# A change to a kernel

A Trainium2 kernel in raw Bass for eight cores. Each change is traced through the code before it is run; then its result is given, and at the end why.

## The inputs

From the reference program:

~~~python
kernel_name = 'mk_seq_preln_d1_jaxref_r8_187753'
_drawn_inputs = setup_inputs
def setup_inputs(seed: int=0):
    np.random.seed(seed)
    _w = jnp.asarray
    def _L0_attn_setup():
        import jax, jax.numpy as jnp
        import numpy as np
        N, L, D_IN, H, HD, D_OUT = (4, 256, 128, 16, 64, 128)
        DIM = H * HD
        key = jax.random.key(seed)
        ks = jax.random.split(key, 5)
        s_in = 1.0 / np.sqrt(D_IN)
        s_d = 1.0 / np.sqrt(DIM)
        return {'data': jax.random.normal(ks[0], (N, L, D_IN), jnp.float32), 'W_qkv': jax.random.uniform(ks[1], (D_IN, 3 * DIM), jnp.float32, -s_in, s_in), 'b_qkv': jax.random.uniform(ks[2], (3 * DIM,), jnp.float32, -s_in, s_in), 'W_out': jax.random.uniform(ks[3], (DIM, D_OUT), jnp.float32, -s_d, s_d), 'b_out': jax.random.uniform(ks[4], (D_OUT,), jnp.float32, -s_d, s_d)}
    _L0_attn_in = _L0_attn_setup()
    def _L0_ffn_setup():
        import jax, jax.numpy as jnp
        import numpy as np
        E = 8
        H = 128
        M = 256
        K = 2
        SE = 1
        BSZ, SEQ = (2, 128)
        W_SCALE = 0.02
        key = jax.random.key(seed)
        ks = jax.random.split(key, 9)
        return {'x': jax.random.normal(ks[0], (BSZ, SEQ, H), jnp.float32), 'gate_w': jax.random.normal(ks[1], (E, H), jnp.float32) * W_SCALE, 'beta': jnp.zeros((E,), jnp.float32), 'gate_proj_w': jax.random.normal(ks[2], (E, H, M), jnp.float32) * W_SCALE, 'up_proj_w': jax.random.normal(ks[3], (E, H, M), jnp.float32) * W_SCALE, 'down_proj_w': jax.random.normal(ks[4], (E, M, H), jnp.float32) * W_SCALE, 'shared_gate_w': jax.random.normal(ks[5], (SE, H, M), jnp.float32) * W_SCALE, 'shared_up_w': jax.random.normal(ks[6], (SE, H, M), jnp.float32) * W_SCALE, 'shared_down_w': jax.random.normal(ks[7], (SE, M, H), jnp.float32) * W_SCALE}
    _L0_ffn_in = _L0_ffn_setup()
    _d = {'L0_attn_data': _L0_attn_in['data'], 'L0_attn_W_qkv': _L0_attn_in['W_qkv'], 'L0_attn_b_qkv': _L0_attn_in['b_qkv'], 'L0_attn_W_out': _L0_attn_in['W_out'], 'L0_attn_b_out': _L0_attn_in['b_out'], 'L0_ffn_gate_w': _L0_ffn_in['gate_w'], 'L0_ffn_beta': _L0_ffn_in['beta'], 'L0_ffn_gate_proj_w': _L0_ffn_in['gate_proj_w'], 'L0_ffn_up_proj_w': _L0_ffn_in['up_proj_w'], 'L0_ffn_down_proj_w': _L0_ffn_in['down_proj_w'], 'L0_ffn_shared_gate_w': _L0_ffn_in['shared_gate_w'], 'L0_ffn_shared_up_w': _L0_ffn_in['shared_up_w'], 'L0_ffn_shared_down_w': _L0_ffn_in['shared_down_w']}
    _x0 = _d['L0_attn_data']
    _d['L0_attn_data'] = jax.random.normal(jax.random.fold_in(jax.random.key(seed), 1), (8, 512, 128), dtype=_x0.dtype)
    del _x0
    return _d
def setup_inputs(seed=0):
    import zlib
    import numpy as np
    out = dict(_drawn_inputs(seed))
    spreads = {'L0_ffn_beta': (0.0, 0.8)}
    factors = {'L0_attn_W_qkv': 3.154,
     'L0_attn_b_out': 3.063,
     'L0_ffn_gate_w': 8.0,
     'L0_ffn_gate_proj_w': 8.0,
     'L0_ffn_up_proj_w': 8.0,
     'L0_ffn_down_proj_w': 8.0,
     'L0_ffn_shared_gate_w': 6.906,
     'L0_ffn_shared_up_w': 6.82,
     'L0_ffn_shared_down_w': 6.831}
    for name, (base, spread) in spreads.items():
        noise = np.random.default_rng([zlib.crc32(name.encode()), seed]).standard_normal(out[name].shape)
        drawn = base * np.exp(spread * noise) if base else spread * noise
        out[name] = jnp.asarray(drawn.astype(out[name].dtype))
    for name, factor in factors.items():
        out[name] = (out[name] * factor).astype(out[name].dtype)
    return out
~~~

## The kernel

This version passes the check below. Parts that the changes do not touch are left out, as marked.

~~~python
from contextlib import ExitStack
import numpy as np
import concourse.bacc as bacc
import concourse.mybir as mybir
from concourse.bass_utils import run_bass_kernel_spmd
F32, F32R, F16, U32 = mybir.dt.float32, mybir.dt.float32r, mybir.dt.float16, mybir.dt.uint32
ALU, ACT, AX = mybir.AluOpType, mybir.ActivationFunctionType, mybir.AxisListType
NCORES = 8
P = 128
L = 512
D = 128
HD = 64
NPAIR = 8
DIM = 2 * HD * NPAIR
KT = L // P
NE, M = 8, 256
MT = M // P
NEXP = NE + 1
WE = 2 * M + MT * D
EPS = 1e-5
SCALE = float(HD) ** -0.5
SHIFT = 32.0
VD = 2 * HD + 1
RAW_SLOTS = 5
BIAS_AT = 2 * P
GATE_AT = BIAS_AT + 3 * NPAIR + 1
FIRST_COLS = GATE_AT + 2 * NE
def build_program():
    nc = bacc.Bacc("TRN2", target_bir_lowering=False, num_devices=NCORES)
    def given(name, shape):
        return nc.dram_tensor(name, shape, F32, kind="ExternalInput").ap()
# ... lines 32 to 38 left out
    out_t = nc.dram_tensor("out_t", (D, L), F32, kind="ExternalOutput").ap()
    ctx = ExitStack()
    with ctx:
        def sb(name, shape, dt):
            return ctx.enter_context(nc.sbuf_tensor(name, shape, dt))
        def sem(name):
            return ctx.enter_context(nc.semaphore(name))
        def sems(names):
            return [sem(n) for n in names.split()]
        def bank(name, cols=512):
            return ctx.enter_context(nc.psum_tensor(name, [P, cols], F32))
        def wait(eng, s, n):
            if n > 0:
                eng.wait_ge(s, n)
# ... lines 53 to 66 left out
        q1, q2, k1, k2 = (qk[:, :, :, j] for j in range(4))
        nat = sb("nat", [P, 2, 4, L], F32R)
        oT = sb("oT", [P, 2, L], F32R)
        kept = w_exp[:, NEXP - 3:, :, :].rearrange("p n s w -> p (n s w)")
# ... lines 71 to 83 left out
        first = sb("first_s", [P, FIRST_COLS], F32)
        bias, gate = first[:, BIAS_AT:GATE_AT], first[:, GATE_AT:]
        eps = sb("eps", [P, 1], F32)
        stats = sb("stats", [P, KT, 6], F32)
# ... lines 88 to 95 left out
        both = sb("both", [P, KT, 2, NE], F32)
        c_pad = wv[:, 0, 0:KT * P].rearrange("p (t r) -> p t r", t=KT)
        c_hl = c_pad[:, :, 0:2 * NE].rearrange("p t (s e) -> p t s e", s=2)
        sel16 = sb("sel16", [P, NE], F32)
        h_sp = qk[:, 0].rearrange("p h s q -> p (h s q)").rearrange("p (b s m q) -> p b s m q", b=2, s=2, m=MT)
        sl = e32[:, 0].rearrange("p (m q) -> p m q", m=MT)
        sc = e32[:, 1].rearrange("p (m q) -> p m q", m=MT)
        prob32 = prob[:, :, :, :, :].rearrange("p a b c d -> p (a b c d)").bitcast(F32)
        hf = prob32[:, 0:4 * L].rearrange("p (b m q) -> p b m q", b=2, m=MT)
        o_out = prob32[:, 6 * L:7 * L]
        cT = nat[:, 0, 0]
        sel = nat[:, 0, 1:3].rearrange("r j (e m) -> r (j e) m", m=P)
        o_chan = raw[:, (RAW_SLOTS - 1) * WE:(RAW_SLOTS - 1) * WE + L]
        qk_pair, ox_pair = bank("qk_bank", 2 * L), bank("ox_bank", 2 * L)
        qv_bank, k_bank = qk_pair[:, 0:L], qk_pair[:, L:]
        o_bank, x_bank = ox_pair[:, 0:L], ox_pair[:, L:]
        s_bank = [bank(f"scores{i}", 2 * L) for i in range(2)]
        quarter = [b[:, s * L:(s + 1) * L] for b in s_bank for s in range(2)]
        H = L // 2
        HALF = [slice(j * H, (j + 1) * H) for j in range(2)]
        HT = KT // 2
        LAST = NPAIR - 1
        KEPT = 4
        def o_at(u):
            return xn if u % 2 else o_sb
        def oT_at(u):
            return kept[:, u * 2 * L:(u + 1) * 2 * L].rearrange("p (s q) -> p s q", s=2) if u < KEPT else oT
        s_x = sems("x_in0 x_in1")
        s_xt = sem("xt_in")
        s_wr = sems("raw_qk0_in raw_qk1_in raw_v_in raw_qk_second_in raw_qk_rest_in raw_wo_in")
        s_cst, s_oz, s_sel, s_eps, s_stat, s_mv, s_lv, s_rstd, s_xn = sems("identity o_zeros selectors eps stats mean_var log_var rstd normalised")
        s_tr, s_xh, s_xl, s_x2 = sems("x_transposed x_hi x_lo residual_by_tokens")
        s_whi, s_wsp = sems("w_hi w_split")
        s_v, s_vh, s_vl, s_ones, s_k2 = sems("v_done v_hi v_lo v_ones k2_ones")
        s_q, s_k, s_kf, s_ot, s_y, s_mt = sems("q_done k_done first_copies ot_done y_done mt_done")
        s_mm, s_sm, s_pv, s_exp = sems("max_mm scores_done pv_done exp_done")
        s_qh, s_kh, s_oh, s_mr = sems("q_hi k_hi o_hi mrow")
        s_ql, s_kl, s_ol, s_mx, s_on, s_rec, s_ya, s_pl, s_pd = sems("q_lo k_lo o_lo maxed o_norm o_rec y_acc p_lo p_lo_vector")
        s_put = [sems(f"put_even{h} put_odd{h}") for h in range(2)]
        s_of, s_wo, s_xv, s_ph = sems("ones_first wo_lo x_hi_vector last_p_hi")
        s_mp = sems("m_put0 m_put1")
        s_er = sems(" ".join(f"raw_expert{i}" for i in range(RAW_SLOTS)))
        s_eh, s_el, s_ev = sems("expert_hi expert_lo expert_lo_vector")
        s_gs, s_lg, s_rt, s_sg, s_cz = sems("gate_split logits route_step route_exp c_zeros")
        s_rw, s_ct, s_cx = sems("router_weights c_transposed c_by_expert")
        s_oc, s_osp = sems("o_by_channels o_split")
        m_cb = sem("c_bcast")
        m_g, m_u, m_silu, m_sc, m_h, m_hh, m_hl, m_hv, m_dn = sems("g_done u_done silu scaled h_done h_hi h_lo h_lo_vector down_done")
        m_end = sem("last_down_done")
        s_o, s_out = sems("out_done out_put")
        PUT = 4 * 16
        def put_count(u):
            return PUT * ((u + 1) // 2)
        def split3(pe, out_ap, sta_hi, sta_lo, mov_hi, mov_lo, start=True, stop=True):
            pe.matmul(out_ap, sta_hi, mov_hi, start=start, stop=False)
            pe.matmul(out_ap, sta_hi, mov_lo, start=False, stop=False)
            return pe.matmul(out_ap, sta_lo, mov_hi, start=False, stop=stop)
        x2_bank = (qv_bank, quarter[3])
        xT_bank = (o_bank, quarter[1], quarter[1], o_bank)
        def ln_tiles(g):
            for i in range(HT):
                t = (g % 2) * HT + i
                yield t, (xn[:, t, :] if g < 2 else x2_bank[g % 2][:, i * D:(i + 1) * D])
        def ln_stats(dve, g):
            for t, src in ln_tiles(g):
                dve.bn_stats(stats[:, t, :], src).then_inc(s_stat, 1)
        def ln_aggr(dve, g):
            dve.wait_ge(s_stat, HT * (g + 1))
            for t, _ in ln_tiles(g):
                dve.bn_aggr(mv[:, t, :], stats[:, t, :]).then_inc(s_mv, 1)
        def ln_rstd(act, g):
            ts = slice((g % 2) * HT, (g % 2 + 1) * HT)
            act.wait_ge(s_mv, HT * (g + 1))
            act.activation(logvar[:, ts], mv[:, ts, 1], ACT.Ln, bias=eps[:, 0:1]).then_inc(s_lv, 1)
            act.wait_ge(s_lv, g + 1)
            act.activation(rstd[:, ts], logvar[:, ts], ACT.Exp, scale=-0.5).then_inc(s_rstd, 1)
        def ln_norm(dve, g):
            dve.wait_ge(s_rstd, g + 1)
            for t, src in ln_tiles(g):
                dve.tensor_scalar(xn[:, t, :], src, mv[:, t, 0:1], rstd[:, t:t + 1],
                                  ALU.subtract, ALU.mult).then_inc(s_xn, 1)
        def ln_transpose(pe, g):
            for i, (t, _) in enumerate(ln_tiles(g)):
                pe.wait_ge(s_xn, HT * g + i + 1)
                last = pe.transpose(xT_bank[g][:, i * P:(i + 1) * P], xn[:, t, :], ident[:, :])
            last.then_inc(s_tr, 1)
        def xT_high(act, g):
            act.wait_ge(s_tr, g + 1)
            act.activation(xT_hi[:, HALF[g % 2]], xT_bank[g][:, 0:H], ACT.Copy).then_inc(s_xh, 1)
        def xT_high_vector(dve):
            dve.wait_ge(s_tr, 4)
            dve.tensor_copy(xT_hi[:, HALF[1]], xT_bank[3][:, 0:H]).then_inc(s_xv, 1)
        def xT_low(dve, g):
            dve.wait_ge(s_xv, 1) if g == 3 else dve.wait_ge(s_xh, g + 1)
            dve.tensor_tensor(xT_lo[:, HALF[g % 2]], xT_bank[g][:, 0:H],
                              xT_hi[:, HALF[g % 2]].bitcast(F32), ALU.subtract).then_inc(s_xl, 1)
        FIRST, SECOND = 2, 4
        w_parts = [(wqk[:, 0, :, 0, :], wqk[:, 0, :, 1, :], first[:, 0:BIAS_AT].rearrange("p (s d) -> p s d", s=2)),
# ... lines 194 to 197 left out
                   (wo[:, :, 0, :], wo[:, :, 1, :], raw_wo)]
        def weight_hi(act, n):
            hi, _, src = w_parts[n]
            act.wait_ge(s_wr[n], 16)
            act.activation(hi, src, ACT.Copy).then_inc(s_whi, 1)
        def weight_lo(eng, n):
            hi, lo, src = w_parts[n]
            eng.wait_ge(s_whi, n + 1)
            eng.tensor_tensor(lo, src, hi.bitcast(F32), ALU.subtract).then_inc(s_wsp, 1)
        def wo_low(pool, j):
            hi, lo, src = w_parts[5]
            pool.wait_ge(s_whi, 6)
            rs = slice(j * NPAIR // 2, (j + 1) * NPAIR // 2)
            pool.tensor_tensor(lo[:, rs], src[:, rs], hi[:, rs].bitcast(F32), ALU.subtract).then_inc(s_wo, 1)
        def expert_hi(act, n):
            act.wait_ge(s_er[n % RAW_SLOTS], 16 * (n // RAW_SLOTS + 1))
            act.activation(w_exp[:, n, 0], raw_exp[n % RAW_SLOTS], ACT.Copy).then_inc(s_eh, 1)
        def expert_lo(eng, n, part=slice(0, WE)):
            eng.wait_ge(s_eh, n + 1)
            return eng.tensor_tensor(w_exp[:, n, 1, part], raw_exp[n % RAW_SLOTS][:, part],
                                     w_exp[:, n, 0, part].bitcast(F32), ALU.subtract)
        def load_expert(sp, n):
            if n < RAW_SLOTS - 1:
                sp.wait_ge(s_wsp, 4 if n == 0 else 5)
            elif n < RAW_SLOTS:
                sp.wait_ge(s_wo, 2)
            else:
                sp.wait_ge(s_el, n - RAW_SLOTS + 1)
            sp.dma_start(raw_exp[n % RAW_SLOTS], exp_in[n]).then_inc(s_er[n % RAW_SLOTS], 16)
        VCHUNKS, VH, VT = 8, 4, 2
        def v_chunk(i):
            heads, tiles = (i // 2) * VH, (i % 2) * VT
            return slice(heads, heads + VH), slice(tiles, tiles + VT)
        def v_bank(i):
            return (o_bank, x_bank)[i] if i < 2 else x_bank
        def v_bank4(i):
            return v_bank(i)[:, :].rearrange("p (t h d) -> p t h d", t=VT, d=HD)
        def v_at(i, part):
            hs, ts = v_chunk(i)
            return v_hl[:, ts, hs, (slice(0, HD), slice(HD + 1, VD))[part]]
        def max_pair(u, j):
            if u == 0:
                return (s_bank[0], s_bank[1], qk_pair, qk_pair)[j]
            return ox_pair if j == 0 or (j == 2 and u < LAST) else qk_pair
        def mt_at(u, h=0):
            if u == 0:
                return (quarter[2][0:1, :], qv_bank[0:HD + 1, :])[h]
            return k_bank[0:2 * KT, 0:P]
        def piece(i):
            return i // 2, i % 2
        LOW_VECTOR = [4 * LAST - 1, 4 * LAST, 4 * LAST + 3]
        def wait_low(eng, n):
            if n in LOW_VECTOR:
                eng.wait_ge(s_pd, LOW_VECTOR.index(n) + 1)
            else:
                eng.wait_ge(s_pl, n + 1 - sum(m < n for m in LOW_VECTOR))
        tail_o_bank = (o_bank, k_bank, o_bank, quarter[1])
        tail_ot_bank = (quarter[0], k_bank)
        def keep_warm(pe, bank, times):
            for _ in range(times):
                pe.transpose(bank[:, 0:P], ident[:, :], ident[:, :])
        def qk_bank(u, s):
            return (o_bank, x_bank)[s] if u == 1 else (qv_bank, k_bank)[s]
        def pe_qk(pe, u):
            pe.wait_ge(s_wsp, u + 1 if u < FIRST else 4 if u < SECOND else 5)
            for s in range(2):
                w = wqk[:, u, s]
                if s == 1 and u > 1:
                    pe.wait_ge(s_mr, u + 1)
                split3(pe, qk_bank(u, s), w[:, 0], w[:, 1], xT_hi, xT_lo).then_inc((s_q, s_k)[s], 1)
        def pe_v(pe, i):
            hs, ts = v_chunk(i)
            cols = slice(hs.start * HD, hs.stop * HD)
            for j in range(VT):
                t = slice((ts.start + j) * P, (ts.start + j + 1) * P)
                last = split3(pe, v_bank(i)[:, j * VH * HD:(j + 1) * VH * HD], xT_hi[:, t], xT_lo[:, t],
                              wv[:, 0, cols], wv[:, 1, cols])
            last.then_inc(s_v, 1)
        def pe_max_first(pe, h, j):
            hs = slice(h * HD, (h + 1) * HD)
            for i in range(2):
                t = 2 * j + i
                pe.matmul(max_pair(0, 2 * h + j)[:, i * L:(i + 1) * L], nat[hs, 0, 0, t * P:(t + 1) * P], nat[hs, 0, 2, :],
                          start=True, stop=True).then_inc(s_mm, 1)
        def pe_max(pe, u, j):
            for h in range(2):
                hs = slice(h * HD, (h + 1) * HD)
                pe.matmul(max_pair(u, j)[:, h * L:(h + 1) * L], nat[hs, u % 2, 0, j * P:(j + 1) * P], nat[hs, u % 2, 2, :],
                          start=True, stop=True).then_inc(s_mm, 1)
        def pe_mt_first(pe, h):
            for t in range(KT):
                last = pe.transpose(mt_at(0, h)[:, t * P:(t + 1) * P], o_sb[:, t, 0:(1, HD + 1)[h]], ident[:, :])
            last.then_inc(s_mt, 1)
        def pe_mt(pe, u):
            pe.wait_ge(s_mx, 4 * u + 4)
            pe.transpose(mt_at(u), mx[:, :, :], ident[:, :]).then_inc(s_mt, 1)
        def scores_first_at(i):
            h, half = piece(i)
            return h, slice(h * HD, (h + 1) * HD), half, [s_bank[i % 2][:, j * L:(j + 1) * L] for j in range(2)]
        def pe_scores_first(pe, i):
            h, hs, half, dst = scores_first_at(i)
            wait(pe, s_exp, i - 1)
            for j in range(2):
                ts = slice((2 * half + j) * P, (2 * half + j + 1) * P)
                split3(pe, dst[j], nat[hs, 0, 2, ts], nat[hs, 0, 3, ts], nat[hs, 0, 0, :], nat[hs, 0, 1, :], stop=False)
        def pe_shift_first(pe, i):
            h, hs, half, dst = scores_first_at(i)
            pe.wait_ge(s_mr, h + 1)
            for j in range(2):
                last = pe.matmul(dst[j], ones_first[hs, :], m_first[hs, :], start=False, stop=True)
            last.then_inc(s_sm, 1)
        def pe_scores(pe, u, i):
# ... lines 310 to 313 left out
            R = HD + 1
            tiles, qs = (range(HT * half, HT * (half + 1)), slice(0, L)) if u < LAST else (range(KT), HALF[half])
            for at, t in enumerate(tiles):
                ts = slice(t * P, (t + 1) * P)
# ... lines 318 to 322 left out
        def pe_pv(pe, u, h, qs, bank=o_bank, first=0):
            for q in qs:
                dst = bank[:, (q - first) * (HD + 1):(q - first + 1) * (HD + 1)]
                for t in range(KT):
                    hi = prob[:, 0, h, t, q * P:(q + 1) * P]
                    lo = prob[:, 1, h, t, q * P:(q + 1) * P]
                    v = v_hl[:, t, 2 * u + h, :]
                    pe.matmul(dst, hi, v[:, 0:HD + 1], start=(t == 0), stop=False)
                    pe.matmul(dst[:, 0:HD], hi, v[:, HD + 1:], start=False, stop=False)
                    last = pe.matmul(dst, lo, v[:, 0:HD + 1], start=False, stop=(t == KT - 1))
            return last
        def pe_pv_first(pe, u, h):
            for i in range(2):
                wait_low(pe, 4 * u + 2 * h + i)
            if h == 0:
                pe.wait_ge(s_vl, 2 * (u // 2) + 2)
            if (u, h) != (LAST - 1, 1):
                wait(pe, s_on, 2 * u + h)
        def ot_bank(u):
            return x_bank if u < LAST - 2 else qv_bank
        def pe_ot(pe, u):
            pe.wait_ge(s_on, 2 * u + 2)
            for t in range(KT):
                last = pe.transpose(ot_bank(u)[:, t * P:(t + 1) * P], o_at(u)[:, t, :], ident[:, :])
            last.then_inc(s_ot, 1)
        def pe_y(pe, u):
            pe.wait_ge(s_ol, u + 1)
            o = oT_at(u)
            last = split3(pe, x_bank[:, :], wo[:, u, 0], wo[:, u, 1], o[:, 0], o[:, 1], start=(u == KEPT), stop=(u == LAST - 1))
            if u >= KEPT:
                last.then_inc(s_y, 1)
        def pe_unit_first(pe):
            pe_qk(pe, 0)
            keep_warm(pe, quarter[3], 5)
            pe.wait_ge(s_qh, 1)
            pe.wait_ge(s_kh, 1)
            pe_max_first(pe, 0, 0)
            pe_max_first(pe, 0, 1)
            pe_qk(pe, 1)
            pe.wait_ge(s_mx, 2)
            pe_mt_first(pe, 0)
            pe.wait_ge(s_ql, 1)
            pe.wait_ge(s_kf, 1)
            pe_max_first(pe, 1, 0)
            pe.wait_ge(s_kl, 1)
            pe.wait_ge(s_of, 3)
            pe_scores_first(pe, 0)
            pe_shift_first(pe, 0)
            pe.wait_ge(s_mx, 3)
            pe_max_first(pe, 1, 1)
            pe.wait_ge(s_qh, 2)
            pe.wait_ge(s_kh, 2)
            pe.wait_ge(s_kf, 3)
            pe_max(pe, 1, 0)
            pe_scores_first(pe, 1)
            pe_shift_first(pe, 1)
            pe.wait_ge(s_mx, 4)
            pe_mt_first(pe, 1)
            pe.wait_ge(s_mx, 5)
            pe_max(pe, 1, 2)
            pe_scores_first(pe, 2)
            pe.wait_ge(s_mr, 2)
            pe_max(pe, 1, 1)
            pe_shift_first(pe, 2)
            pe.wait_ge(s_wsp, 3)
            pe.wait_ge(s_mx, 6)
            pe_v(pe, 0)
            pe_v(pe, 1)
            pe.wait_ge(s_mx, 7)
            pe_max(pe, 1, 3)
            pe_scores_first(pe, 3)
            pe_shift_first(pe, 3)
            pe_mt(pe, 1)
            pe_qk(pe, 2)
            pe.wait_ge(s_vl, 2)
            pe_v(pe, 2)
            pe.wait_ge(s_ones, 1)
            pe_pv_first(pe, 0, 0)
            pe_pv(pe, 0, 0, range(KT)).then_inc(s_pv, 1)
            pe.wait_ge(s_k2, 1)
            pe_scores(pe, 1, 0)
        def pe_max_early(pe, u, v):
            pe.wait_ge(s_qh, v + 1)
            pe.wait_ge(s_kh, v + 1)
            pe.wait_ge(s_on, 2 * u - 1)
            if u == 1:
                pe.wait_ge(s_vl, 3)
            else:
                pe.wait_ge(s_ol, u - 1)
            pe_max(pe, v, 0)
        def pe_max_second(pe, v):
            pe.wait_ge(s_ql, v + 1)
            pe.wait_ge(s_kl, v + 1)
            pe_max(pe, v, 1)
        def pe_max_late(pe, u, v):
            pe.wait_ge(s_on, 2 * u)
            pe_max(pe, v, 2)
            pe.wait_ge(s_mx, 4 * v + 2)
            pe_max(pe, v, 3)
# ... lines 422 to 464 left out
        def pe_tail_pv(pe, h, j):
            n = 2 * h + j
            wait_low(pe, 4 * LAST + n)
            pe.wait_ge(s_on, 2 * LAST - 1 + n)
            pe_pv(pe, LAST, h, range(j * HT, (j + 1) * HT), tail_o_bank[n], j * HT).then_inc(s_pv, 1)
# ... lines 470 to 484 left out
        def pe_tail_ot(pe, j):
            pe.wait_ge(s_on, 2 * LAST + 3 + j)
            if j == 0:
                pe.wait_ge(s_exp, 4 * LAST + 3)
            for i in range(HT):
                last = pe.transpose(tail_ot_bank[j][:, i * P:(i + 1) * P], o_at(LAST)[:, j * HT + i, :], ident[:, :])
            last.then_inc(s_ot, 1)
        def pe_tail_x2(pe, j):
            pe.wait_ge(s_oc, j + 1)
            for i in range(HT):
                ts = slice((j * HT + i) * P, (j * HT + i + 1) * P)
                dst = x2_bank[j][:, i * D:(i + 1) * D]
                last = pe.matmul(dst, o_chan[:, ts], raw_wo[:, LAST], start=False, stop=(i == HT - 1))
            last.then_inc(s_x2, 1)
        def pe_tail(pe):
            pe_scores(pe, LAST, 1)
            pe.wait_ge(s_mr, LAST + 2)
            pe_pv_first(pe, LAST - 1, 1)
            pe_pv(pe, LAST - 1, 1, range(KT), k_bank).then_inc(s_pv, 1)
# ... lines 504 to 532 left out
            keep_warm(pe, quarter[2], 3)
        def act_hi(act, u, s):
            act.wait_ge((s_q, s_k)[s], u + 1)
            if u == 2:
                act.wait_ge(s_sm, 4)
            elif u > 2:
                for h in range(2):
                    act.wait_ge(s_put[h][u % 2], put_count(u - 2))
            act.activation(nat[:, u % 2, 2 * s], qk_bank(u, s), ACT.Identity,
                           bias=bias[:, s * NPAIR + u:s * NPAIR + u + 1]).then_inc((s_qh, s_kh)[s], 1)
        def act_copy(act, dst, u, s):
            b = s * NPAIR + u
            act.activation(dst, qk_bank(u, s), ACT.Identity, bias=bias[:, b:b + 1]).then_inc(s_kf, 1)
        def act_vh(act, i):
            act.wait_ge(s_v, i + 1)
            act.activation(v_at(i, 0), v_bank4(i), ACT.Copy).then_inc(s_vh, 1)
        def prob_at(u, i, part):
            h, half = piece(i)
            if u < LAST:
                return prob[:, part, h, HT * half:HT * (half + 1), :]
            return prob[:, part, h, :, HALF[half]]
        def by_tile(u, t):
            return t.rearrange("p (t q) -> p t q", t=HT if u < LAST else KT)
        def act_exp(act, u, i):
            n, h = 4 * u + i, piece(i)[0]
            act.wait_ge(s_sm, n + 1)
            if n >= 2:
                wait_low(act, n - 2)
            wait(act, s_pv, 2 * u + h - 1)
            act.activation(e32[:, i % 2, :], s_bank[i % 2][:, :], ACT.Exp, scale=SCALE)
            act.activation(prob_at(u, i, 0), by_tile(u, s_bank[i % 2][:, :]), ACT.Exp, scale=SCALE).then_inc(s_exp, 1)
        def act_exp_last(act):
            act.wait_ge(s_sm, 4 * NPAIR)
            wait_low(act, 4 * NPAIR - 3)
            act.activation(prob_at(LAST, 3, 0), by_tile(LAST, s_bank[1][:, :]), ACT.Exp, scale=SCALE).then_inc(s_ph, 1)
            act.activation(e32[:, 1, :], s_bank[1][:, :], ACT.Exp, scale=SCALE).then_inc(s_exp, 1)
        def p_low(eng, u, i):
            eng.wait_ge(s_exp, 4 * u + i + 1)
            lows = s_pd if 4 * u + i in LOW_VECTOR else s_pl
            eng.tensor_tensor(prob_at(u, i, 1), by_tile(u, e32[:, i % 2, :]), prob_at(u, i, 0), ALU.subtract).then_inc(lows, 1)
        def act_oh(act, u):
            act.wait_ge(s_ot, u + 1)
            wait(act, s_y, u - KEPT)
            act.activation(oT_at(u)[:, 0], ot_bank(u)[:, :], ACT.Identity,
                           bias=bias[:, 2 * NPAIR + u:2 * NPAIR + u + 1]).then_inc(s_oh, 1)
        def act_oc(act, j):
            act.wait_ge(s_ot, LAST + j + 1)
            act.wait_ge(s_el, RAW_SLOTS)
            act.activation(o_chan[:, HALF[j]], tail_ot_bank[j][:, 0:H], ACT.Identity,
                           bias=bias[:, 2 * NPAIR + LAST:2 * NPAIR + LAST + 1]).then_inc(s_oc, 1)
        def dve_ol(dve, u):
            dve.wait_ge(s_oh, u + 1)
            dve.scalar_tensor_tensor(out=oT_at(u)[:, 1], in0=ot_bank(u)[:, :], scalar=bias[:, 2 * NPAIR + u:2 * NPAIR + u + 1],
                                     in1=oT_at(u)[:, 0].bitcast(F32), op0=ALU.add, op1=ALU.subtract).then_inc(s_ol, 1)
        def dve_lo(dve, u, s):
            dve.wait_ge((s_qh, s_kh)[s], u + 1)
            dve.scalar_tensor_tensor(out=nat[:, u % 2, 2 * s + 1], in0=qk_bank(u, s),
                                     scalar=bias[:, s * NPAIR + u:s * NPAIR + u + 1],
                                     in1=nat[:, u % 2, 2 * s].bitcast(F32), op0=ALU.add,
                                     op1=ALU.subtract).then_inc((s_ql, s_kl)[s], 1)
        def dve_vl(dve, i):
            dve.wait_ge(s_vh, i + 1)
            dve.tensor_tensor(v_at(i, 1), v_bank4(i), v_at(i, 0), ALU.subtract).then_inc(s_vl, 1)
        def dve_max(dve, u, j, place=None):
            if j == 0 and u > 1:
                dve.wait_ge(s_mt, u + 1)
            dve.wait_ge(s_mm, 8 * u + 2 * (j if place is None else place) + 2)
            out = mx[:, :, j] if u > 0 else o_sb[:, (j % 2) * 2:(j % 2) * 2 + 2, (j // 2) * HD]
            dve.reduce_max(out, max_pair(u, j)[:, :].rearrange("p (b k) -> p b k", b=2), AX.X).then_inc(s_mx, 1)
        def dve_mr_first(dve, h):
            dve.wait_ge(s_mt, h + 1)
            row = slice(h * HD, h * HD + 1)
            dve.tensor_scalar(m_first[row, :], mt_at(0, h)[row, :], -1.0, SHIFT, ALU.mult, ALU.add).then_inc(s_mr, 1)
        def dve_mr(dve, u):
            dve.wait_ge(s_mt, u + 2)
            for h in range(2):
                wait(dve, s_mp[h], 16 * (u - 1))
            dve.tensor_scalar(m_row[:, :], mt_at(u), -1.0, SHIFT, ALU.mult, ALU.add).then_inc(s_mr, 1)
        def dve_norm(dve, u, h, src, ts, n):
            dve.wait_ge(s_pv, n + 1)
            wait(dve, s_on, n)
            o3 = src.rearrange("p (q d) -> p q d", d=HD + 1)
            tiles = ts.stop - ts.start
            dve.reciprocal(rec[:, ts].unsqueeze(2), o3[:, :, HD:HD + 1]).then_inc(s_rec, 1)
            dve.wait_ge(s_rec, n + 1)
            wait(dve, s_ot, u - 1)
            dve.tensor_tensor(o_at(u)[:, ts, h * HD:(h + 1) * HD], o3[:, :, 0:HD],
                              rec[:, ts].unsqueeze(2).to_broadcast([P, tiles, HD]), ALU.mult).then_inc(s_on, 1)
        def dve_norm_head(dve, u, h, bank=o_bank):
            dve_norm(dve, u, h, bank[:, 0:KT * (HD + 1)], slice(0, KT), 2 * u + h)
        def dve_ya(dve):
            dve.wait_ge(s_y, LAST - KEPT)
            dve.wait_ge(s_xt, 16)
            for j in range(2):
                dve.scalar_tensor_tensor(out=yT[:, HALF[j]], in0=x_bank[:, HALF[j]], scalar=bias[:, 3 * NPAIR:],
                                         in1=yT[:, HALF[j]], op0=ALU.add, op1=ALU.add).then_inc(s_ya, 1)
        def dve_unit_first(dve):
            dve_lo(dve, 0, 0)
            dve.wait_ge(s_oz, 1)
            for j in range(2):
                dve_max(dve, 0, j)
            dve.wait_ge(s_of, 3)
            dve_mr_first(dve, 0)
            for j in range(2, 4):
                dve_max(dve, 0, j)
            dve_max(dve, 1, 0)
            dve_mr_first(dve, 1)
            for place, j in enumerate((2, 1, 3)):
                dve_max(dve, 1, j, place + 1)
            dve_vl(dve, 0)
            dve_mr(dve, 1)
            dve_vl(dve, 1)
            dve.wait_ge(s_ql, 2)
            dve.wait_ge(s_kl, 2)
            dve_lo(dve, 2, 0)
            dve_vl(dve, 2)
            dve_norm_head(dve, 0, 0)
            dve_lo(dve, 2, 1)
        def dve_unit(dve, u):
            v, w = u + 1, u + 2
            dve_max(dve, v, 0)
            dve_max(dve, v, 1)
            dve_norm_head(dve, u - 1, 1)
            dve_max(dve, v, 2)
            dve_max(dve, v, 3)
            dve_vl(dve, u + 2)
            dve_mr(dve, v)
            dve_norm_head(dve, u, 0)
            dve_ol(dve, u - 1)
            for s in range(2):
                dve_lo(dve, w, s)
        def dve_unit_last(dve):
            u, v = LAST - 1, LAST
            for j in range(2):
                dve_max(dve, v, j)
            dve_norm_head(dve, u - 1, 1)
            for j in range(2, 4):
                dve_max(dve, v, j)
            dve_mr(dve, v)
            dve_norm_head(dve, u, 0)
            p_low(dve, u, 3)
            dve_ol(dve, u - 1)
        def dve_tail_norm(dve, h, j):
            dve_norm(dve, LAST, h, tail_o_bank[2 * h + j][:, 0:HT * (HD + 1)], slice(j * HT, (j + 1) * HT), 2 * LAST + 2 * h + j)
# ... lines 677 to 695 left out
        def put(sp, u, h):
            sp.wait_ge(s_ql, u + 1)
            sp.wait_ge(s_kh, u + 1)
            if u > 2:
                sp.wait_ge(s_sm, 4 * (u - 2) + 2 * h + 2)
            A, B = slice(0, HD), slice(HD, P)
            src, par = (A, B)[h], u % 2
            sp.dma_start(qk[A, par, h, 0:3].bitcast(F32), nat[src, par, 0:3].bitcast(F32)).then_inc(s_put[h][par], 16)
            sp.dma_start(k2[A, par, h].bitcast(F32), nat[src, par, 2].bitcast(F32)).then_inc(s_put[h][par], 16)
            sp.dma_start(qk[B, par, h, 0].bitcast(F32), nat[src, par, 0].bitcast(F32)).then_inc(s_put[h][par], 16)
            sp.wait_ge(s_kl, u + 1)
            sp.dma_start(qk[B, par, h, 2].bitcast(F32), nat[src, par, 3].bitcast(F32)).then_inc(s_put[h][par], 16)
        def put_m(sp, u, h):
            sp.wait_ge(s_mr, u + 2)
            sp.dma_start(q2[HD:HD + 1, u % 2, h, :].bitcast(F32), m_row[h * KT:(h + 1) * KT, :].bitcast(F32)).then_inc(s_mp[h], 16)
        g_bank, u_bank = quarter[0:2], quarter[2:4]
# ... lines 712 to 715 left out
        def logits(pe, j):
            for t in range(j * HT, (j + 1) * HT):
                ts = slice(t * P, (t + 1) * P)
                last = split3(pe, k_bank[:, t * NE:(t + 1) * NE], xT_hi[:, ts], xT_lo[:, ts], gsp[:, 0, :], gsp[:, 1, :])
            return last
        def bcast(pe, n):
            pe.wait_ge(s_sel, 2)
            pe.wait_ge(s_cx, 1)
            wait(pe, m_sc, MT * (n - 2))
            pe.matmul(c_bank[n % 2], sel[:, n - 1], cT, start=True, stop=True).then_inc(m_cb, 1)
        def wait_split(pe, n):
            if n in LATE:
                pe.wait_ge(s_ev, 2 * (LATE.index(n) + 1))
            else:
                pe.wait_ge(s_el, n + 1)
        def up_gate(pe, n, k, cols=slice(0, L)):
            g = slice(k * P, (k + 1) * P)
            wait(pe, m_silu, MT * (n - 1) + k + 1)
            return split3(pe, g_bank[k][:, cols], w_exp[:, n, 0, g], w_exp[:, n, 1, g], xT_hi[:, cols], xT_lo[:, cols])
        def up_value(pe, n, k, cols=slice(0, L)):
            u = slice(M + k * P, M + (k + 1) * P)
            wait(pe, m_h, MT * (n - 1) + k + 1)
            return split3(pe, u_bank[k][:, cols], w_exp[:, n, 0, u], w_exp[:, n, 1, u], xT_hi[:, cols], xT_lo[:, cols])
# ... lines 739 to 756 left out
        def up_first(pe):
            wait_split(pe, 0)
            up_gate(pe, 0, 0, HALF[0])
            pe.wait_ge(s_xl, 4)
            logits(pe, 1).then_inc(s_lg, 1)
            up_gate(pe, 0, 0, HALF[1]).then_inc(m_g, 1)
            up_value(pe, 0, 0).then_inc(m_u, 1)
            up_gate(pe, 0, 1).then_inc(m_g, 1)
            up_value(pe, 0, 1).then_inc(m_u, 1)
        def down_half(pe, n, k, bank, cols, start, stop):
            hs, d = h_sp[:, n % 2], slice(2 * M + k * D, 2 * M + (k + 1) * D)
            if n < NEXP - 1:
                wait_h_low(pe, n, k)
            pe.matmul(bank[:, cols], w_exp[:, n, 0, d], hs[:, 0, k, cols], start=start, stop=False)
            pe.matmul(bank[:, cols], w_exp[:, n, 0, d], hs[:, 1, k, cols], start=False, stop=False)
            return pe.matmul(bank[:, cols], w_exp[:, n, 1, d], hs[:, 0, k, cols], start=False, stop=stop)
        def down(pe, n):
# ... lines 774 to 777 left out
            else:
# ... lines 779 to 782 left out
                for j in range(2):
                    pe.wait_ge(m_hv, 1) if j == 0 else pe.wait_ge(m_hl, END + 3)
                    down_half(pe, n, 1, end_bank[j], HALF[j], False, True).then_inc(m_end, 1)
        def h_high(act, n, k):
            act.wait_ge(m_h, MT * n + k + 1)
            wait(act, m_dn, n - 1)
            act.activation(h_sp[:, n % 2, 0, k], hf[:, n % 2, k], ACT.Copy).then_inc(m_hh, 1)
        def h_low(eng, n, k):
            eng.wait_ge(m_hh, MT * n + k + 1)
            hs = h_sp[:, n % 2]
            eng.tensor_tensor(hs[:, 1, k], hf[:, n % 2, k], hs[:, 0, k].bitcast(F32), ALU.subtract).then_inc(m_hl, 1)
        def wait_h_low(eng, n, k):
            wait(eng, m_hl, MT * n + k + 1)
        END = MT * (NEXP - 1)
        def end_high(act, k, j):
            act.wait_ge(m_h, END + k + 1 + k * j)
            if k + j == 0:
                act.wait_ge(m_dn, NEXP - 2)
            act.activation(h_sp[:, (NEXP - 1) % 2, 0, k, HALF[j]], hf[:, (NEXP - 1) % 2, k, HALF[j]], ACT.Copy).then_inc(m_hh, 1)
        def end_low(eng, k, j, done):
            eng.wait_ge(m_hh, END + 2 * k + j + 1)
            hs = h_sp[:, (NEXP - 1) % 2]
            eng.tensor_tensor(hs[:, 1, k, HALF[j]], hf[:, (NEXP - 1) % 2, k, HALF[j]], hs[:, 0, k, HALF[j]].bitcast(F32),
                              ALU.subtract).then_inc(done, 1)
        EARLY = LAST - 1
        LATE = range(EARLY, NEXP)
        with nc.Block() as block:
            @block.sync
            def _(sp):
                for j in range(2):
                    ts = slice(j * HT, (j + 1) * HT)
                    sp.dma_start(xn[:, ts, :], x_in[j]).then_inc(s_x[j], 16)
                sp.dma_start(first[:, :], first_in).then_inc(s_wr[0], 16)
                sp.dma_start(raw_qk[:, 1:FIRST], wqk_in[0]).then_inc(s_wr[1], 16)
                for j in range(2):
                    sp.wait_ge(s_x[j], 16)
                sp.wait_ge(s_wr[0], 16)
                sp.dma_start(raw_v, wv_in).then_inc(s_wr[2], 16)
                sp.dma_start(raw_qk[:, FIRST:SECOND], wqk_in[1]).then_inc(s_wr[3], 16)
                sp.dma_start(raw_qk[:, SECOND:], wqk_in[2]).then_inc(s_wr[4], 16)
                sp.dma_start(raw_wo, wo_in).then_inc(s_wr[5], 16)
                sp.dma_start(yT[:, :], xt_in).then_inc(s_xt, 16)
                for h in range(2):
# ... lines 826 to 837 left out
                for j in range(2):
                    sp.wait_ge(s_o, j + 1)
                    sp.dma_start(out_t[:, HALF[j]], o_out[:, HALF[j]]).then_inc(s_out, 16)
                sp.wait_ge(s_out, 32)
            @block.gpsimd
            def _(pool):
# ... lines 844 to 851 left out
                pool.wait_ge(s_cst, 2)
                pool.tensor_tensor(sel16[:, :], ident[:, 0:NE], ident[:, NE:2 * NE], ALU.add).then_inc(s_sel, 1)
                pool.memset(w_exp[:, NEXP - 1, 0, 0:P + L].bitcast(F32), 0.0).then_inc(s_of, 1)
                pool.wait_ge(s_of, 1)
# ... lines 856 to 860 left out
                pool.wait_ge(s_kf, 1)
                pool.tensor_tensor(nat[:, 0, 3], k_first, nat[:, 0, 2].bitcast(F32), ALU.subtract).then_inc(s_kl, 1)
                weight_lo(pool, 2)
                pool.wait_ge(s_kf, 2)
                pool.wait_ge(s_ql, 1)
                pool.tensor_tensor(nat[:, 1, 1], q_second, nat[:, 1, 0].bitcast(F32), ALU.subtract).then_inc(s_ql, 1)
                pool.wait_ge(s_kf, 3)
                pool.tensor_tensor(nat[:, 1, 3], k_second, nat[:, 1, 2].bitcast(F32), ALU.subtract).then_inc(s_kl, 1)
                p_low(pool, 0, 0)
                weight_lo(pool, 3)
                for i in range(1, 4):
                    p_low(pool, 0, i)
                weight_lo(pool, 4)
                pool.wait_ge(s_wr[0], 16)
                pool.tensor_copy(gsp[:, 0, :], gate[:, 0:NE]).then_inc(s_gs, 1)
                pool.wait_ge(s_gs, 2)
                pool.tensor_tensor(gsp[:, 1, :], gate[:, 0:NE], gsp[:, 0, :].bitcast(F32), ALU.subtract).then_inc(s_gs, 1)
                for u in range(1, LAST):
                    for i in range(4):
# ... lines 880 to 899 left out
                pool.wait_ge(s_osp, 1)
                pool.tensor_tensor(oT[:, 1], o_chan, oT[:, 0].bitcast(F32), ALU.subtract).then_inc(s_osp, 1)
                pool.wait_ge(s_rw, 1)
                for n in range(NEXP - 1):
# ... lines 904 to 909 left out
            def _(dve):
# ... lines 911 to 921 left out
                xT_low(dve, 1)
                dve.wait_ge(s_wr[0], 16)
                dve_unit_first(dve)
                for u in range(1, LAST - 1):
# ... lines 926 to 929 left out
                def step(ins):
                    ins.then_inc(s_rt, 1)
                    steps[0] += 1
                    return steps[0]
                def by_expert(t):
                    return t.unsqueeze(1).to_broadcast([P, KT, NE])
                def scaled(n, k):
                    dve.wait_ge(m_silu, MT * n + k + 1)
                    dve.wait_ge(m_cb, n)
                    wait(dve, m_h, MT * (n - 1) + k + 1 if n > 1 else 0)
                    dve.tensor_tensor(sc[:, k], c_bank[n % 2], sl[:, k], ALU.mult).then_inc(m_sc, 1)
                def product(n, k):
                    dve.wait_ge(m_u, MT * n + k + 1)
                    dve.wait_ge(m_sc, MT * (n - 1) + k + 1) if n > 0 else dve.wait_ge(m_silu, k + 1)
                    wait_h_low(dve, n - 2, k)
                    dve.tensor_tensor(hf[:, n % 2, k], u_bank[k], (sc if n > 0 else sl)[:, k], ALU.mult).then_inc(m_h, 1)
                dve.wait_ge(s_gs, 3)
                dve.wait_ge(s_sg, 1)
                n = step(dve.tensor_tensor(zb, lg_bank, by_expert(gate[:, NE:]), ALU.add))
                dve.wait_ge(s_rt, n)
                for t in range(KT):
# ... lines 951 to 953 left out
                for t in range(KT):
                    n = step(dve.max_index(idx[:, t, :], top[:, t, :], zb[:, t, :]))
                half = step(dve.tensor_scalar(cw, sig, 0.5, 0.5, ALU.mult, ALU.add))
                dve.wait_ge(s_rt, n)
                n = step(dve.tensor_copy(tmp, idx[:, :, :]))
# ... lines 959 to 961 left out
                dve.wait_ge(s_rt, n)
                n = step(dve.tensor_tensor(mask, both[:, :, 0, :], both[:, :, 1, :], ALU.add))
                dve.wait_ge(s_rt, n)
                n = step(dve.tensor_tensor(cw, cw, mask, ALU.mult))
# ... lines 966 to 968 left out
                dve.wait_ge(s_rt, n)
                dve.tensor_tensor(c_hl[:, :, 1, :], cw, c_hl[:, :, 0, :].bitcast(F32), ALU.subtract).then_inc(s_rw, 1)
                def late_low(i):
                    part = slice(i % 2 * (WE // 2), (i % 2 + 1) * (WE // 2))
                    expert_lo(dve, LATE[i // 2], part).then_inc(s_ev, 1)
                product(0, 1)
                dve.wait_ge(s_ct, 1)
                dve.tensor_copy(cT, ct_bank).then_inc(s_cx, 1)
                for n in range(1, NEXP):
                    scaled(n, 0)
                    product(n, 0)
                    scaled(n, 1)
                    if n < NEXP - 1:
                        product(n, 1)
                    if n <= 2 * len(LATE):
                        late_low(n - 1)
                dve.wait_ge(m_u, MT * NEXP)
                dve.wait_ge(m_sc, MT * (NEXP - 1))
                for j in range(2):
                    dve.tensor_tensor(hf[:, (NEXP - 1) % 2, 1, HALF[j]], u_bank[1][:, HALF[j]], sc[:, 1, HALF[j]],
                                      ALU.mult).then_inc(m_h, 1)
                end_low(dve, 1, 0, m_hv)
                dve.wait_ge(m_dn, NEXP - 1)
                dve.tensor_tensor(yT[:, :], y_bank[:, :], yT[:, :], ALU.add).then_inc(s_ya, 1)
                dve.wait_ge(s_ya, 3)
                for j in range(2):
                    dve.wait_ge(m_end, j + 1)
                    dve.tensor_tensor(o_out[:, HALF[j]], end_bank[j][:, HALF[j]], yT[:, HALF[j]], ALU.add).then_inc(s_o, 1)
            @block.scalar
            def _(act):
                act.preload_act_table_set("natural_log_exp_and_others")
                act.wait_ge(s_eps, 1)
                for g in range(2):
                    ln_rstd(act, g)
                xT_high(act, 0)
                weight_hi(act, 0)
                xT_high(act, 1)
                act.wait_ge(s_wr[0], 16)
                for s in range(2):
                    act_hi(act, 0, s)
                act_copy(act, k_first, 0, 1)
                weight_hi(act, 1)
                weight_hi(act, 2)
                act_hi(act, 1, 0)
                act_copy(act, q_second, 1, 0)
                act_hi(act, 1, 1)
                act_copy(act, k_second, 1, 1)
                act_exp(act, 0, 0)
                weight_hi(act, 3)
                act.wait_ge(s_kl, 1)
                act_exp(act, 0, 1)
                weight_hi(act, 4)
                act_exp(act, 0, 2)
                for i in range(2):
                    act_vh(act, i)
                act_exp(act, 0, 3)
                act_hi(act, 2, 0)
                act_vh(act, 2)
                act_hi(act, 2, 1)
                act_exp(act, 1, 0)
                for u in range(1, LAST):
                    act_exp(act, u, 1)
                    if u == 1:
                        weight_hi(act, 5)
                    expert_hi(act, u - 1)
                    act_exp(act, u, 2)
                    if u + 2 < VCHUNKS:
                        act_vh(act, u + 2)
                    act_exp(act, u, 3)
                    act_oh(act, u - 1)
                    if u + 2 < NPAIR:
                        for s in range(2):
                            act_hi(act, u + 2, s)
                    if u + 1 < LAST:
                        act_exp(act, u + 1, 0)
# ... lines 1044 to 1056 left out
                def silu(n, k):
                    act.wait_ge(m_g, MT * n + k + 1)
                    if n > 1:
                        act.wait_ge(m_sc, MT * (n - 2) + k + 1)
                    elif n == 1:
                        act.wait_ge(m_h, k + 1)
                    act.activation(sl[:, k], g_bank[k], ACT.Silu).then_inc(m_silu, 1)
# ... lines 1064 to 1109 left out
_PROGRAM = {}
def kernel(L0_attn_data, L0_attn_W_qkv, L0_attn_b_qkv, L0_attn_W_out, L0_attn_b_out, L0_ffn_gate_w,
# ... lines 1112 to 1115 left out
    def partition_first(a):
        return a.reshape(-1, P, *a.shape[1:]).swapaxes(0, 1)
    wqk = w_qkv[:, :2 * DIM].reshape(D, 2, NPAIR, P).transpose(0, 2, 1, 3)
    bias = np.concatenate([b_qkv.reshape(3 * NPAIR, P).T, np.asarray(L0_attn_b_out).reshape(D, 1)], axis=1)
    gate = np.concatenate([np.asarray(L0_ffn_gate_w).T, np.broadcast_to(np.asarray(L0_ffn_beta), (P, NE))], axis=1)
    every = [np.concatenate([np.asarray(s), np.asarray(r)]) for s, r in (
# ... lines 1122 to 1138 left out
~~~

## The check

Each version is built for the chip and then run in the instruction-level simulator with its race detector on. The run must end, and the outputs must be finite and agree with the reference within bounds. A version can fail by a data race, a semaphore race, a deadlock, NaN or inf, wrong values, a read of memory that it has not written, or a refusal by the build. The simulator fills memory that was never written with NaN and refuses most reads of bytes that still belong to an earlier tile.

## Change 1, to the kernel above

~~~diff
--- before.py
+++ after.py
@@ -129,7 +129,7 @@
         s_v, s_vh, s_vl, s_ones, s_k2 = sems("v_done v_hi v_lo v_ones k2_ones")
         s_q, s_k, s_kf, s_ot, s_y, s_mt = sems("q_done k_done first_copies ot_done y_done mt_done")
         s_mm, s_sm, s_pv, s_exp = sems("max_mm scores_done pv_done exp_done")
-        s_qh, s_kh, s_oh, s_mr = sems("q_hi k_hi o_hi mrow")
+        s_qa, s_qh, s_kh, s_oh, s_mr = sems("first_q_hi q_hi k_hi o_hi mrow")
         s_ql, s_kl, s_ol, s_mx, s_on, s_rec, s_ya, s_pl, s_pd = sems("q_lo k_lo o_lo maxed o_norm o_rec y_acc p_lo p_lo_vector")
         s_put = [sems(f"put_even{h} put_odd{h}") for h in range(2)]
         s_of, s_wo, s_xv, s_ph = sems("ones_first wo_lo x_hi_vector last_p_hi")
@@ -260,7 +260,7 @@
             return (o_bank, x_bank)[s] if u == 1 else (qv_bank, k_bank)[s]
         def pe_qk(pe, u):
             pe.wait_ge(s_wsp, u + 1 if u < FIRST else 4 if u < SECOND else 5)
-            for s in range(2):
+            for s in (1, 0) if u == 0 else (0, 1):
                 w = wqk[:, u, s]
                 if s == 1 and u > 1:
                     pe.wait_ge(s_mr, u + 1)
@@ -354,9 +354,10 @@
         def pe_unit_first(pe):
             pe_qk(pe, 0)
             keep_warm(pe, quarter[3], 5)
+            pe.wait_ge(s_kh, 1)
+            pe.wait_ge(s_qa, 1)
+            pe_max_first(pe, 0, 0)
             pe.wait_ge(s_qh, 1)
-            pe.wait_ge(s_kh, 1)
-            pe_max_first(pe, 0, 0)
             pe_max_first(pe, 0, 1)
             pe_qk(pe, 1)
             pe.wait_ge(s_mx, 2)
@@ -1000,14 +1001,16 @@
                 act.wait_ge(s_eps, 1)
                 for g in range(2):
                     ln_rstd(act, g)
+                weight_hi(act, 0)
                 xT_high(act, 0)
-                weight_hi(act, 0)
                 xT_high(act, 1)
-                act.wait_ge(s_wr[0], 16)
-                for s in range(2):
-                    act_hi(act, 0, s)
+                act_hi(act, 0, 1)
+                act.wait_ge(s_q, 1)
+                for j in range(2):
+                    act.activation(nat[:, 0, 0, HALF[j]], qk_bank(0, 0)[:, HALF[j]], ACT.Identity,
+                                   bias=bias[:, 0:1]).then_inc((s_qa, s_qh)[j], 1)
+                weight_hi(act, 1)
                 act_copy(act, k_first, 0, 1)
-                weight_hi(act, 1)
                 weight_hi(act, 2)
                 act_hi(act, 1, 0)
                 act_copy(act, q_second, 1, 0)
~~~

### Trace

1. The hunks in order.
 - Semaphores: `sems("first_q_hi q_hi k_hi o_hi mrow")` adds `s_qa`.
 - `pe_qk`: for u == 0 the loop runs s = 1, then 0. It touches k_bank, qv_bank, `s_k` and `s_q`.
 - `pe_unit_first`: waits become `s_kh` 1 and `s_qa` 1, then `pe_max_first(pe, 0, 0)`, then `s_qh` 1, then `pe_max_first(pe, 0, 1)`. It touches `nat[:, 0, 0]`, `nat[:, 0, 2]` and both score pairs.
 - Scalar block: `weight_hi(act, 0)` moves before `xT_high(act, 0)`. The explicit `s_wr[0]` wait goes. `act_hi(act, 0, 1)` comes first, then two half-width q activations incrementing `s_qa` and `s_qh`. `weight_hi(act, 1)` moves before the k_first copy.

2. Names and count. Five targets receive five names. Adding up the printed `sem` and `sems` calls gives 93 before the change and 94 after. The Trainium skill's overview gives 256 hardware semaphores per core, of which some are reserved, and this fits. `HALF` is defined well before the scalar block runs.

3. Does the reversed order in `pe_qk` give a counter the wrong meaning? For u = 0, s = 1: split3 writes k_bank and increments `s_k` to 1. Then s = 0: it writes qv_bank and increments `s_q` to 1. Each counter belongs to its own matrix, and `if s == 1 and u > 1` is false at u = 0. For u = 1 the loop is (0, 1) into o_bank and x_bank, raising `s_q` and `s_k` to 2. For u = 7 it is (0, 1) as well. The precedence of `for s in (1, 0) if u == 0 else (0, 1)` gives the intended iterable.

4. PSUM banks during this overlap. ACT may read k_bank after `s_k` 1 while PE writes qv_bank, and these are separate 2 KiB banks of `qk_pair`. The q halves start after `act.wait_ge(s_q, 1)`, when PE has finished qv_bank. PE then runs `keep_warm` into quarter[3] and `pe_max_first(pe, 0, 0)` into s_bank[0], neither of which is qv_bank.

5. Can DVE read qv_bank while ACT reads its second half? `dve_lo(dve, 0, 0)` waits for `s_qh` 1, and that increment is attached to the j = 1 activation. The j = 0 one precedes it on ACT. The Trainium skill's PSUM page says that ScalarE's queue is strict FIFO and that an increment on an engine instruction fires on completion. Hence both halves are over when DVE starts. ACT next runs `weight_hi(act, 1)` from SBUF, then the k_first copy out of k_bank, while DVE is in qv_bank. No bank is shared.

6. Which columns does the early max read? `pe_max_first(pe, 0, 0)` has t = 2·0 + i = 0, 1, so it reads `nat[0:64, 0, 0, 0:128]` and `[128:256]`. HALF[0] is 0:256, written by the activation that increments `s_qa`. The moving operand `nat[0:64, 0, 2, :]` is k_hi, complete at `s_kh` 1. ACT may be writing 256:512 at that time, which is disjoint.
 `pe_max_first(pe, 0, 1)` has t = 2, 3, columns 256:512, and follows `pe.wait_ge(s_qh, 1)`. The split falls exactly on the tile boundary.

7. Values of the halves. Before, `act_hi(0, 0)` used Identity with bias column s·8 + u = 0 over 512 columns. Now `bias=bias[:, 0:1]` is used over 256 + 256 columns of the same bank into the same row of nat. The output is F32R in SBUF, the input fp32 PSUM, the bias [128, 1] in SBUF: all legal for ScalarE. Its increments number one on `s_qa` and one on `s_qh`, so `act_hi(act, 1, 0)` still makes `s_qh` 2.

8. The removed `act.wait_ge(s_wr[0], 16)`. Who now protects `bias`, which lies in `first`? `weight_hi(act, 0)` executes `act.wait_ge(s_wr[n], 16)` with n = 0, earlier in the same stream. All bias reads come later on ACT.

9. Consumers that might have read q_hi relying on `s_kh`. Previously k_hi came after q_hi, so `s_kh` 1 implied q_hi. Now it does not.
 - `put` waits `s_ql` u + 1 as well, and `s_ql` 1 follows `dve_lo(0, 0)`, which waited for `s_qh`.
 - `pe_max_first(pe, 1, 0)` follows `s_qh` 1 on PE.
 - `pe_scores_first(pe, 0)` follows `s_ql` 1 and `s_kl` 1.
 - Pool reads k_first and `nat[:, 0, 2]` after `s_kf` 1, which follows k_hi on ACT.
 - `pe_max_early` works on v ≥ 2 and waits for both counters.
 None is left resting on the old implication.

10. Weight order. `s_whi` rises from `weight_hi` 0, 1, 2, in that order still, so `weight_lo`'s wait for n + 1 keeps its meaning. The callers of `weight_lo` 0 and 1 are on lines left out, as are PE's lines before `pe_unit_first`.
 Could `s_wsp` now be raised by part 1 before part 0? `weight_hi(act, 1)` is behind `act.wait_ge(s_q, 1)`. That needs `pe_qk(pe, 0)` to finish, and this waited for `s_wsp` 1. So part 1's low cannot start until part 0's increment was consumed, whichever engines do them.

11. Does moving `weight_hi(act, 0)` ahead of `xT_high` let PE use xT early? `s_wsp` 1 alone never implied `xT_high(act, 1)`, nor xT_lo's second half. That protection must come from a separate wait, untouched by the diff, on a line left out. `xT_high` still waits on `s_tr`, and `s_xh` still climbs 1, 2.

12. Cycles. ACT: `weight_hi(0)` waits only for a DMA that sync issues without any wait. `xT_high(0)` and `(1)` need PE transposes, and those need normalised tiles whose `s_rstd` ACT has already given. `act_hi(0, 1)` needs `s_k` 1, and the q halves need `s_q` 1; PE issues both without needing ACT between them. `weight_hi(1)` needs raw_qk0, another DMA issued without waits. PE at `s_kh` and `s_qa` needs only those ACT steps, and DVE's `dve_lo` needs `s_qh`. Pool's k_first work needs `s_kf` 1, raised after `weight_hi(1)`, which does not depend on that k_first work. No loop forms.

13. Bank reuse afterwards. `pe_max_first(pe, 1, 0)` writes both banks of `qk_pair`. It waits for `s_ql` 1 (DVE's read of qv_bank done, hence both ACT halves) and `s_kf` 1 (last ACT read of k_bank). The later copy of k_first merely delays this PE step. `pe_max_first(0, 0)` overwrites quarter[1], last used for xT group 1. Its readers feed the xT values that `pe_qk(0)` consumed, and the guard in front of that is untouched.

14. Weighing. No fault follows from the printed lines. The riskiest new access is PE reading `nat[0:64, 0, 0, 0:256]` while ACT still writes 256:512. It is closed by `pe.wait_ge(s_qa, 1)` together with t = 0, 1, and the other half by `pe.wait_ge(s_qh, 1)`. The remaining uncertainty is in the omitted lines of the startup. The forecast is that the version passes.

Verdict before the run: it passes the check (chance of passing: 90 in 100).

### Result

The version passed the check. It also gave the right result on a Trainium2 chip.

## Why change 1 passed

A near version failed with a data race:

~~~text
PsumBankConflict: PSUM bank conflict (core 0): DVE READ(qk_bank) and the earlier Activation READ(qk_bank) both use PSUM bank 0, partitions 0-31, and nothing orders them: the earlier instruction is Activation instruction #10 and engine DVE is only synchronized with Activation instructions through #9.
Prior Instruction I-914 : ACT Activation out=[dt.float32r@nat_set+256:[[4096, 128], [1, 256]]] in=[dt.float32@qk_bank_set+256:[[1024, 128], [1, 256]], dt.float32@first_s_set+256:[[297, 128], [1, 1]], 1, 0] func=ActivationFunctionType.Identity  update:S[q_hi]++1
[cut]
~~~

From that version to this one:

~~~diff
--- before.py
+++ after.py
@@ -629,9 +629,5 @@
                                          in1=yT[:, HALF[j]], op0=ALU.add, op1=ALU.add).then_inc(s_ya, 1)
         def dve_unit_first(dve):
-            for j in range(2):
-                dve.wait_ge((s_qa, s_qh)[j], 1)
-                low = dve.scalar_tensor_tensor(out=nat[:, 0, 1, HALF[j]], in0=qk_bank(0, 0)[:, HALF[j]], scalar=bias[:, 0:1],
-                                               in1=nat[:, 0, 0, HALF[j]].bitcast(F32), op0=ALU.add, op1=ALU.subtract)
-            low.then_inc(s_ql, 1)
+            dve_lo(dve, 0, 0)
             dve.wait_ge(s_oz, 1)
             for j in range(2):
~~~

The split q_hi copy could most easily have broken at its second half. ACT reads `qk_bank(0, 0)[:, HALF[1]]` from the bank that DVE also reads for q_lo. Here `dve_lo(dve, 0, 0)` begins with a wait on `s_qh` for 1, and only the j = 1 activation raises it. ACT's FIFO has finished the j = 0 half by then.

The near version's DVE ran its j = 0 half after `dve.wait_ge((s_qa, s_qh)[j], 1)`, that is, `s_qa` alone. The message pairs that DVE read with ACT instruction #10, whose input is `qk_bank_set+256` and whose update is `S[q_hi]++1`, with DVE ordered only through #9. The columns are disjoint, yet both reads are in PSUM bank 0. The PSUM page decides it: two engines may not access one bank × quadrant at once, and reads against reads collide too. The message applies the same rule.

PE may use the early half because it reads `nat[:, 0, 0]`, which is SBUF. `pe_max_first(pe, 0, 0)` takes t = 0, 1, columns 0:256, behind `s_qa`; t = 2, 3 come behind `s_qh`. k_hi is covered by `pe.wait_ge(s_kh, 1)`. The passing version was also right on a chip; the near version on a chip: not run.

The trace in hindsight. The forecast was right. Step 5 decided it: it asked exactly what the near run shows, whether DVE can read qv_bank during ACT's second half, and closed it with the wait on `s_qh`. One detail of step 12 is false: `weight_hi(act, 1)` waits for `s_wr[1]`, which is named `raw_qk1_in`, not for raw_qk0; that DMA too is issued before any wait on sync, so the step's conclusion holds. Step 14 ranked the SBUF column split as the riskiest access, while the near run broke in PSUM. Step 2's totals recount to 93 and 94. Step 10 rested partly on left-out callers of `weight_lo`, and step 11 on a left-out wait for the xT values; the pass bears both out for this build.

To carry over. When one engine's read of a PSUM bank is split into halves with their own semaphores, check that every other engine's later access to that bank × quadrant is ordered behind the last half, even if its columns are disjoint. Readers of the first half's columns of the SBUF result may start on the first half; another engine's access to that bank × quadrant may not, unless the last half is itself ordered behind that access.
